# A change to a kernel

A Trainium2 kernel in raw Bass. Each change is traced through the code before it is run; then its result is given, and at the end why.

## The inputs

From the reference program:

~~~python
kernel_name = 'mk_xattn_ffn_d1_seqx_r4_7d4b97'
~~~

The reference program's inputs, by name, type and shape:

~~~text
x: float32 [4, 1024, 256]
ctx_1024: float32 [4, 77, 256]
mask_BxS2_bk0: bool [4, 77]
L0_xattn_Wq: float32 [256, 256]
L0_xattn_bq: float32 [256]
L0_xattn_Wk: float32 [256, 256]
L0_xattn_bk: float32 [256]
L0_xattn_Wv: float32 [256, 256]
L0_xattn_bv: float32 [256]
L0_xattn_Wo: float32 [256, 256]
L0_xattn_bo: float32 [256]
L0_ffn_Wr: float32 [256, 8]
L0_ffn_W1: float32 [8, 256, 1024]
L0_ffn_W2: float32 [8, 1024, 256]
~~~

## The kernel

This version passes the check below. Parts that the changes do not touch are left out, as marked.

~~~python
from contextlib import ExitStack
import numpy as np
import concourse.bass as bass
from concourse import mybir
from concourse.alu_op_type import AluOpType as ALU
F32 = mybir.dt.float32
BF16 = mybir.dt.bfloat16
I32 = mybir.dt.int32
U8 = mybir.dt.uint8
ACT = mybir.ActivationFunctionType
AX = mybir.AxisListType
P = 128
B, S, D = 4, 1024, 256
H = 16
DH = D // H
SK = 77
E, FF = 8, 1024
TOK = B * S
CAP = int(1.25 * TOK / E)
KD = D // P
HH = H // KD
HQ = HH // 2
TPG = 4
GT = TPG * P
NG = TOK // GT
GPB = S // GT
CH = -(-HH * SK // P)
PAD = (CH * P - HH * SK)
FC = FF // P
SC = CAP // P
MIN_TILES = 2
BANK = 512
ROW = D + 4
MEAN, RSTD, GATE, TOKEN = D, D + 1, D + 2, D + 3
EPS = 1e-5
MASKED = -3.0e38
FAR = 65536.0
GPI = 2
def wait(eng, sem, value):
    if isinstance(value, int) and value <= 0:
        return
    eng.wait_ge(sem, value)
class Stage:
    def __init__(self, pair, parity):
        self.pair, self.parity = pair, parity
    def count(self, per, more=0):
        if isinstance(self.pair, int):
            return per * (GPI * self.pair + self.parity) + more
        return self.pair * (GPI * per) + (per * self.parity + more)
    def turns(self, per, more=0):
        return self.pair * per + more
def pipeline(eng, step):
    def at(g):
        return Stage(g // GPI, g % GPI) if 0 <= g < NG else None
    def peeled(g):
        step(at(g + 1), at(g), at(g - 1), at(g - 2))
    for g in range(-1, GPI):
        peeled(g)
    with eng.Fori(1, NG // GPI - 1) as pair:
        for par in range(GPI):
            stages = []
            for lag in (-1, 0, 1, 2):
                q = (par - lag) % GPI
                stages.append(Stage(pair + (par - lag - q) // GPI, q))
            step(*stages)
    for g in range(NG - GPI, NG + 2):
        peeled(g)
def experts(eng, step):
    step(Stage(0, 0), Stage(0, 1))
    step(Stage(0, 1), Stage(1, 0))
    with eng.Fori(1, E // GPI - 1) as pair:
        step(Stage(pair, 0), Stage(pair, 1))
        step(Stage(pair, 1), Stage(pair + 1, 0))
    step(Stage(E // GPI - 1, 0), Stage(E // GPI - 1, 1))
    step(Stage(E // GPI - 1, 1), None)
def windows_of(tiles):
    windows = -(-tiles * P // BANK)
    return tiles * P // windows, windows
def skipped_too(c, tiles):
    return 1 if c < tiles - 1 else SC - tiles + 1
def xattn_moe(nc, x, ctxT, mask, wqT, bq, wkT, bk, wvT, bv, woT, bo, wr, w1, w2, out):
    ctx = ExitStack()
    with ctx:
        def sb(name, shape, dt=F32):
            return ctx.enter_context(nc.sbuf_tensor(name, shape, dt))
        def sem(name):
            return ctx.enter_context(nc.semaphore(name))
        slots_dram = nc.dram_tensor("slot_rows", (E * CAP, ROW), F32, kind="Internal").ap()
        ident = sb("ident", [P, P])
        before = sb("before", [P, P], BF16)
        ones = sb("ones", [P, P], BF16)
        headmask = sb("headmask", [P, HH])
        zeros = sb("zeros", [P, ROW])
        token_no = sb("token_no", [P, TOK // P])
        rank = sb("rank", [P, TPG, E])
        neg_half = sb("neg_half", [P, TPG])
        wq_sb = sb("wq_sb", [P, KD, D])
        wk_sb = sb("wk_sb", [P, KD, D])
        wv_sb = sb("wv_sb", [P, KD, D])
        wo_sb = sb("wo_sb", [P, KD, D])
        wr_sb = sb("wr_sb", [P, KD, P])
        bq_sb = sb("bq_sb", [P, KD])
        bk_sb = sb("bk_sb", [P, KD])
        bv_sb = sb("bv_sb", [P, D])
        bo_sb = sb("bo_sb", [P, D])
        ctx_sb = sb("ctx_sb", [P, KD, B * SK])
        mask_u8 = sb("mask_u8", [1, B * SK], U8)
        mask_row = sb("mask_row", [P, B, HQ * SK], BF16)
        x_sb = sb("x_sb", [P, TOK // P, D])
        kT = sb("kT", [P, KD, B * SK])
        kblk_mem = sb("kblk_mem", [P, B * KD * HH * SK])
        v_nat = sb("v_nat", [SK, B, D])
        vblk_mem = sb("vblk_mem", [P, B * KD * CH * P])
        v_now = sb("v_now", [P, KD * CH, P])
        xn = sb("xn", [P, TPG, D])
        xnT = sb("xnT", [P, KD, GT])
        qT = [sb(f"qT{i}", [P, KD, GT]) for i in range(GPI)]
        probs = [sb(f"probs{i}", [P, H * SK + PAD]) for i in range(2)]
        rowmax = sb("rowmax", [P, 2, H])
        sums = sb("sums", [P, TPG, H])
# ... lines 121 to 128 left out
        base = sb("base", [P, TPG, D])
# ... lines 130 to 155 left out
        kflat = kblk_mem[:, :].rearrange("p (b m c) -> p b m c", b=B, m=KD)
# ... lines 157 to 172 left out
        sc_ps = ctx.enter_context(nc.psum_tensor("sc_ps", [P, 4, 512], F32))
        pt = [ctx.enter_context(nc.psum_tensor(f"pt{i}", [P, 512], F32)) for i in range(2)]
        wk = [ctx.enter_context(nc.psum_tensor(f"wk{i}", [P, 512], F32)) for i in range(2)]
        scores = sc_ps[:, :, 0:HQ * SK].rearrange("p q (h k) -> p q h k", h=HQ)
        kv_loaded = sem("kv_loaded")
# ... lines 178 to 186 left out
        y_sent = [sem(f"y_sent{i}") for i in range(GPI)]
        consts_set = sem("consts_set")
        consts_cut = sem("consts_cut")
        mask_ready = sem("mask_ready")
        kT_ps = sem("kT_ps")
        kT_ready = sem("kT_ready")
        kblk_ready = sem("kblk_ready")
        v_ps = sem("v_ps")
        v_nat_ready = sem("v_nat_ready")
# ... lines 196 to 199 left out
        rstd1_step = sem("rstd1_step")
        rstd1_ready = sem("rstd1_ready")
        xn_ready = sem("xn_ready")
        xb_ready = sem("xb_ready")
        xnT_ps = sem("xnT_ps")
        xnT_ready = sem("xnT_ready")
        q_ps = sem("q_ps")
        q_ready = sem("q_ready")
        scores_ready = sem("scores_ready")
        rowmax_ready = sem("rowmax_ready")
        shifted = sem("shifted")
        probs_ready = sem("probs_ready")
        sums_ready = sem("sums_ready")
        rsum_ready = sem("rsum_ready")
        probsT_ps = sem("probsT_ps")
        probsT_ready = sem("probsT_ready")
        rsum_wide_ready = sem("rsum_wide_ready")
        rsumT_ps = sem("rsumT_ps")
        attn_ps = sem("attn_ps")
# ... lines 219 to 258 left out
        V_PARTS = KD * (HH + sum(1 for h in range(HH) if h * SK // P != ((h + 1) * SK - 1) // P))
        ATTN_W_LOADS = 5
        KV_LOADS = 6
        def group(s, j=0, n=TPG):
            if isinstance(s.pair, int):
                t = TPG * (GPI * s.pair + s.parity) + j
                return slice(t, t + n)
            return bass.ds(s.pair * (GPI * TPG) + (TPG * s.parity + j), n)
        def by_tiles(eng, e, body):
            if isinstance(e.pair, int):
                n = GPI * e.pair + e.parity
                cell = tiles_used[0:1, n:n + 1]
            else:
                cell = tiles_used[0:1, bass.ds(e.pair * GPI + e.parity, 1)]
            used = eng.value_load(cell, min_val=MIN_TILES, max_val=SC)
            for tiles in range(MIN_TILES, SC + 1):
                with eng.If(used == tiles):
                    body(tiles)
        block = ctx.enter_context(nc.Block())
        waits_passed = sem("waits_passed")
        def wait_alone(eng, sem, value):
            wait(eng, sem, value)
            if not isinstance(value, int):
                eng.sem_inc(waits_passed, 1)
        @block.sync
        def _(sp):
            def load_x(s):
                wait(sp, x_loaded[s.parity], s.turns(16))
                sp.dma_start(x_sb[:, group(s), :], x_tiles[:, group(s), :]).then_inc(x_loaded[s.parity], 16)
            sp.sem_inc(base_stored, 16)
# ... lines 289 to 292 left out
            sp.dma_start(wo_sb[:, :, :], woT.rearrange("(k p) n -> p k n", p=P)).then_inc(w_attn_loaded, 16)
            sp.dma_start(bo_sb[:, :], bo.rearrange("(a n) -> a n", a=1).broadcast_to([P, D])).then_inc(w_attn_loaded, 16)
            sp.wait_ge(consts_set, 1)
            sp.dma_start(wr_sb[:, :, 0:E], wr.rearrange("(k p) e -> p k e", p=P)).then_inc(w_attn_loaded, 16)
            with sp.Fori(1, NG // GPI) as pair:
# ... lines 298 to 301 left out
            for h in range(HH):
                r = h * SK
                while r < (h + 1) * SK:
# ... lines 305 to 310 left out
                    r = end
            sp.wait_ge(consts_set, 1)
            sp.dma_start(slots_dram.rearrange("(p s) r -> p s r", p=P),
                         zeros[:, None, :].broadcast_to([P, E * CAP // P, ROW])).then_inc(slots_zeroed, 16)
            def load_weights(e, number):
                sp.dma_start(w1_sb[e.parity], w1[number].rearrange("e (k p) f -> p (e k) f", p=P)).then_inc(w_loaded[e.parity], 16)
                sp.dma_start(w2_sb[e.parity], w2[number].rearrange("e (c p) d -> p (e c) d", p=P)).then_inc(w_loaded[e.parity], 16)
            def step(nxt, cur, prev, old):
                number = GPI * old.pair + old.parity if old and isinstance(old.pair, int) else None
                if number == NG - 3:
                    sp.wait_ge(v_now_ready, B)
                    load_weights(Stage(0, 0), slice(0, 1))
                if number == NG - 2:
                    sp.wait_ge(scores_ready, TOK // P)
                    load_weights(Stage(0, 1), slice(1, 2))
                if number == NG - 1:
                    for par in range(GPI):
                        sp.wait_ge(rows_sent[par], 16 * TOK // P // GPI)
                    for par in range(GPI):
                        load_slots(Stage(0, par))
                if old:
                    wait(sp, base_ready, old.count(1, 2))
                    sp.dma_start(out_tiles[:, group(old), :], base[:, :, :]).then_inc(base_stored, 16)
            def load_slots(e):
                if isinstance(e.pair, int):
                    n = (GPI * e.pair + e.parity) * CAP
                    src = slots_dram[n:n + CAP, :]
                else:
                    src = slots_dram[bass.ds(e.pair * (GPI * CAP) + e.parity * CAP, CAP), :]
                wait(sp, y_ready, e.count(SC, -SC))
                sp.dma_start(srow[e.parity], src.rearrange("(s p) r -> p s r", p=P)).then_inc(srow_loaded[e.parity], 16)
            pipeline(sp, step)
            with sp.Fori(1, E // GPI) as pair:
                for par in range(GPI):
                    e = Stage(pair, par)
                    load_slots(e)
                    wait(sp, y_ps, e.count(SC, -SC))
                    load_weights(e, bass.ds(pair * GPI + par, 1))
            sp.wait_ge(base_stored, 16 * (NG + 1))
        @block.gpsimd
        def _(pool):
            pool.sem_inc(rows_free, GPI)
            pool.sem_inc(scales_ready, 1)
            pool.memset(zeros[:, :], 0.0)
            pool.memset(wr_sb[:, :, :], 0.0).then_inc(consts_set, 1)
            pool.memset(ident[:, :], 1.0)
            pool.memset(before[:, :], 1.0)
            pool.memset(ones[:, :], 1.0)
            pool.memset(headmask[:, :], 1.0)
            pool.memset(taken[:, :], 0.0).then_inc(taken_ready, 1)
            pool.memset(neg_half[:, :], -0.5)
            for q in probs:
                pool.memset(q[:, H * SK:], 0.0)
            pool.memset(mask_row[:, :, :], 0.0).then_inc(consts_set, 1)
            pool.wait_ge(consts_set, 2)
            pool.affine_select(out=ident[:, :], in_=ident[:, :], compare_op=ALU.is_equal, fill=0.0,
                               base=0, pattern=[[-1, P]], channel_multiplier=1)
            pool.affine_select(out=before[:, :], in_=before[:, :], compare_op=ALU.is_gt, fill=0.0,
                               base=0, pattern=[[1, P]], channel_multiplier=-1)
            pool.iota(token_no[:, :], [[P, TOK // P]], base=1, channel_multiplier=1,
                      allow_small_or_imprecise_dtypes=True)
            pool.iota(rank[:, :, :], [[0, TPG], [-1, E]], base=E, channel_multiplier=0,
                      allow_small_or_imprecise_dtypes=True)
            pool.affine_select(out=headmask[:, :], in_=headmask[:, :], compare_op=ALU.is_ge, fill=0.0,
                               base=0, pattern=[[-DH, HH]], channel_multiplier=1).then_inc(consts_cut, 1)
# ... lines 376 to 378 left out
            def inverse_std(s, var, moments, y, yy, result, step, steps, mv):
                def then(k, ins):
                    ins.then_inc(step, 1)
                    (wait_alone if k == 4 else wait)(pool, step, s.count(steps, k))
                wait_alone(pool, moments, s.count(1, 1))
                then(1, pool.tensor_scalar(var[:, :], mv[:, :, 1], EPS, None, ALU.add))
                then(2, pool.tensor_tensor(y[:, :], var[:, :], neg_half[:, :], ALU.pow))
                then(3, pool.tensor_tensor(yy[:, :], y[:, :], y[:, :], ALU.mult))
                then(4, pool.tensor_tensor(yy[:, :], yy[:, :], var[:, :], ALU.mult))
                then(5, pool.tensor_scalar(yy[:, :], yy[:, :], -0.5, 1.5, ALU.mult, ALU.add))
                return pool.tensor_tensor(result, y[:, :], yy[:, :], ALU.mult)
            def rstd_first(s):
                wait(pool, xn_ready, s.count(1))
                inverse_std(s, var1, moments1, y1, yy1, rstd1[:, :], rstd1_step, 5, mv1).then_inc(rstd1_ready, 1)
            def spread_rsum(s):
                wait(pool, rsum_ready, s.count(1, 1))
                wait_alone(pool, rsumT_ps, s.count(KD))
                pool.tensor_copy(rsum_wide[:, :, :].rearrange("p t (h d) -> p t h d", h=H),
                                 rsum[:, :, :, None].broadcast_to([P, TPG, H, DH])).then_inc(rsum_wide_ready, 1)
            def add_output_bias(s):
                wait(pool, xn_ready, s.count(1, 1))
                pool.tensor_tensor(x_sb[:, group(s), :], x_sb[:, group(s), :],
                                   bo_sb[:, None, :].broadcast_to([P, TPG, D]), ALU.add).then_inc(xb_ready, 1)
            def second_rstd(s):
                r = rows[s.parity]
                inverse_std(s, var2, moments2, y2, yy2, rstd2[:, :], rstd2_step, 8, mv2).then_inc(rstd2_step, 1)
                wait_alone(pool, rstd2_step, s.count(8, 6))
                pool.tensor_copy(r[:, :, RSTD], rstd2[:, :]).then_inc(rstd2_step, 1)
                pool.tensor_copy(r[:, :, MEAN], mv2[:, :, 0]).then_inc(rstd2_step, 1)
            def base_scales(s):
                r = rows[s.parity]
                wait_alone(pool, base_ready, s.count(1, 1))
                pool.tensor_scalar(drop[:, :], keep[:, :], 1.0, None, ALU.subtract).then_inc(base_step, 1)
                pool.wait_ge(base_step, s.count(2, 1))
                pool.tensor_tensor(drs[:, :], drop[:, :], r[:, :, RSTD], ALU.mult).then_inc(base_step, 1)
                wait_alone(pool, base_step, s.count(2, 2))
                pool.tensor_scalar(scale_b[:, :], drs[:, :], -1.0, 1.0, ALU.mult, ALU.add)
                pool.tensor_tensor(shift_b[:, :], drs[:, :], r[:, :, MEAN], ALU.mult).then_inc(scales_ready, 1)
            def dispatch(s):
                wait_alone(pool, route_ready, s.count(1, 1))
                for j in range(TPG):
                    pool.indirect_dma_start(slots_dram, bass.IndirectOffsetOnAxis(ap=slot[s.parity][:, j:j + 1], axis=0),
                                            rows[s.parity][:, j, :], None, bounds_check=E * CAP - 1,
                                            oob_is_err=False).then_inc(rows_sent[s.parity], 16)
            def step(nxt, cur, prev, old):
                if prev and old is None:
                    pool.wait_ge(slots_zeroed, 16)
                if prev:
                    spread_rsum(prev)
                if nxt:
                    rstd_first(nxt)
                if cur is None and nxt:
                    for b in range(B):
                        for m in range(KD):
                            if b == 0 and m == 0:
                                pool.wait_ge(kT_ready, KD)
                            pool.tensor_tensor(
                                kblk[:, b, m, :, :],
                                kT[:, m, b * SK:(b + 1) * SK][:, None, :].broadcast_to([P, HH, SK]),
                                headmask[:, :][:, :, None].broadcast_to([P, HH, SK]), ALU.mult).then_inc(kblk_ready, 1)
                    pool.memset(vblk_mem[:, :], 0.0).then_inc(vblk_zeroed, 1)
                    pool.wait_ge(w_attn_loaded, 16 * ATTN_W_LOADS)
                if nxt:
                    add_output_bias(nxt)
                if prev:
                    second_rstd(prev)
                if old:
                    dispatch(old)
                    base_scales(old)
                    wait(pool, rows_sent[old.parity], old.turns(16 * TPG, 16 * TPG))
                    pool.sem_inc(rows_free, 1)
            pipeline(pool, step)
            pool.wait_ge(base_stored, 16 * (NG + 1))
            def send_rows(e, following):
                for c in range(SC):
                    if c == 0:
                        wait(pool, dest_ready, e.count(1, 1))
                    wait_alone(pool, y_ready, e.count(SC, c + 1))
                    pool.indirect_dma_start(out_rows, bass.IndirectOffsetOnAxis(ap=dest[e.parity][:, c:c + 1], axis=0),
                                            y_sb[e.parity][:, c, :], None, bounds_check=TOK - 1,
                                            oob_is_err=False).then_inc(y_sent[e.parity], 16)
            experts(pool, send_rows)
            for par in range(GPI):
                pool.wait_ge(y_sent[par], 16 * SC * E // GPI)
        @block.scalar
        def _(act):
            act.dma_start(ctx_sb[:, :, :], ctxT.rearrange("(k p) n -> p k n", p=P)).then_inc(kv_loaded, 16)
            act.dma_start(wk_sb[:, :, :], wkT.rearrange("(k p) n -> p k n", p=P)).then_inc(kv_loaded, 16)
            act.dma_start(bk_sb[:, :], bk[:, :]).then_inc(kv_loaded, 16)
            act.dma_start(wv_sb[:, :, :], wvT.rearrange("(k p) n -> p k n", p=P)).then_inc(kv_loaded, 16)
            act.dma_start(bv_sb[:, :], bv.rearrange("(a n) -> a n", a=1).broadcast_to([P, D])).then_inc(kv_loaded, 16)
            act.dma_start(mask_u8[:, :], mask.rearrange("(a b) k -> a (b k)", a=1)).then_inc(kv_loaded, 16)
            act.sem_inc(base_ready, 1)
            act.wait_ge(w_attn_loaded, 16 * ATTN_W_LOADS)
            def copy_xnT(s):
                for e in range(KD):
                    wait(act, xnT_ps, s.count(KD, e + 1))
                    act.copy(xnT[:, e, :], wk[e][:, :]).then_inc(xnT_ready, 1)
            def bias_queries(s):
                for m in range(KD):
                    wait(act, q_ps, s.count(KD, m + 1))
                    act.activation(qT[s.parity][:, m, :], wk[m][:, :], ACT.Identity,
                                   bias=bq_sb[:, m:m + 1]).then_inc(q_ready, 1)
            def exponentials(s, j):
                wait(act, shifted, s.count(TPG, j + 1))
                act.activation(probs[j % 2][:, 0:H * SK], probs[j % 2][:, 0:H * SK], ACT.Exp).then_inc(probs_ready, 1)
            def copy_probsT(s, j):
                for r, (c0, n) in enumerate(((0, 4), (4, 4), (8, 2))):
                    wait(act, probsT_ps, s.count(3 * TPG, 3 * j + r + 1))
                    act.copy(probsT[s.parity][:, c0:c0 + n, j * P:(j + 1) * P],
                             pt[r % 2][:, 0:n * P].rearrange("p (c q) -> p c q", c=n)).then_inc(probsT_ready, 1)
            def copy_attn(s, m):
                wait(act, attn_ps, s.count(KD, m + 1))
                wait(act, attnT_ready, s.count(KD, m - 1))
                act.copy(attnU[:, m, :], wk[0][:, :]).then_inc(attnU_ready, 1)
            def place_values(s):
                if isinstance(s.pair, int):
                    src = vblk[:, s.pair, :, :]
                else:
                    src = vblk[:, bass.ds(s.pair, 1), :, :].rearrange("p b c n -> p (b c) n")
                wait(act, v_placed, 16 * V_PARTS)
                wait(act, attn_ps, s.count(KD))
                act.copy(v_now[:, :, :], src).then_inc(v_now_ready, 1)
            def rows_without_expert(s):
                wait(act, scales_ready, s.count(1, 2))
                wait(act, base_stored, s.count(16, 16))
                for j in range(TPG):
                    last = act.activation(base[:, j, :], rows[s.parity][:, j, 0:D], ACT.Identity,
                                          bias=shift_b[:, j:j + 1], scale=scale_b[:, j:j + 1])
                last.then_inc(base_ready, 1)
            def copy_tT(s):
                for k in range(KD):
                    wait(act, tT_ps, s.count(KD, k + 1))
                    act.copy(tT[:, k, :], wk[k][:, :]).then_inc(tT_ready, 1)
            def step(nxt, cur, prev, old):
                if old:
                    copy_tT(old)
                if prev:
                    copy_probsT(prev, TPG - 1)
                if cur:
                    exponentials(cur, 0)
                if prev:
                    copy_attn(prev, 0)
                if old:
                    wait(act, lgT_ps, old.count(1, 1))
                    act.copy(lgT[:, :], wk[1][:, :]).then_inc(lgT_ready, 1)
                if cur:
                    copy_probsT(cur, 0)
                    exponentials(cur, 1)
                if prev:
                    copy_attn(prev, 1)
                if old:
                    wait(act, lsh_ready, old.count(1, 1))
                    act.activation(lexp[:, :, :], lsh[:, :, :], ACT.Exp).then_inc(lexp_ready, 1)
                if cur:
                    copy_probsT(cur, 1)
                    exponentials(cur, 2)
                if nxt:
                    copy_xnT(nxt)
                if cur:
                    copy_probsT(cur, 2)
                    exponentials(cur, 3)
                if nxt:
                    bias_queries(nxt)
                if cur and cur.parity == 0:
                    place_values(cur)
                if old:
                    rows_without_expert(old)
            pipeline(act, step)
            def copy_tT_slots(e):
                wait(act, tT_slots_ps, e.count(3, 1))
                act.copy(tT_slots[:, 0, 0:4 * P], pt[0][:, :]).then_inc(tT_slots_ready, 1)
                wait(act, tT_slots_ps, e.count(3, 2))
                act.copy(tT_slots[:, 1, 0:4 * P], pt[1][:, :]).then_inc(tT_slots_ready, 1)
                wait(act, tT_slots_ps, e.count(3, 3))
                act.copy(tT_slots[:, :, 4 * P:5 * P],
                         pt[0][:, 0:KD * P].rearrange("p (k s) -> p k s", k=KD)).then_inc(tT_slots_ready, 1)
            copy_tT_slots(Stage(0, 0))
            act.wait_ge(tiles_ready, 1)
            def rectify_hidden(e, following):
                def rectify(tiles):
                    n, windows = windows_of(tiles)
                    for f in range(0, FC, 3 - windows):
                        part = windows * f
                        wait(act, hidden_ps, e.count(2 * FC, 2 // windows * (part + 1)))
                        act.activation(hidden[:, f, 0:n], sc_ps[:, part % 4, 0:n],
                                       ACT.Relu).then_inc(hidden_ready[0], 3 - windows)
                by_tiles(act, e, rectify)
                if following:
                    copy_tT_slots(following)
            experts(act, rectify_hidden)
        @block.vector
        def _(dve):
            dve.wait_ge(kv_loaded, 16 * KV_LOADS)
            dve.wait_ge(consts_set, 2)
            dve.tensor_scalar(mask_row[0:1, :, :].rearrange("p b (h k) -> p b h k", h=HQ),
                              mask_u8[:, :].rearrange("p (b k) -> p b k", b=B)[:, :, None, :].broadcast_to([1, B, HQ, SK]),
                              MASKED, None, ALU.mult).then_inc(mask_ready, 1)
            for m in range(KD):
                dve.wait_ge(kT_ps, m + 1)
                dve.tensor_scalar(kT[:, m, :], wk[m][:, 0:B * SK], bk_sb[:, m:m + 1], float(DH) ** -0.5,
                                  ALU.add, ALU.mult).then_inc(kT_ready, 1)
            for i in range(B // 2):
                dve.wait_ge(v_ps, i + 1)
                dve.tensor_tensor(v_nat[:, 2 * i:2 * i + 2, :], pt[i][0:SK, :].rearrange("p (b n) -> p b n", b=2),
                                  bv_sb[0:SK, None, :].broadcast_to([SK, 2, D]), ALU.add).then_inc(v_nat_ready, 1)
            def first_moments(s):
                wait(dve, x_loaded[s.parity], s.turns(16, 16))
                wait(dve, moments1, s.count(1))
                for j in range(TPG):
                    last = dve.bn_stats(bn1[:, j, :], x_sb[:, group(s, j, 1), :].rearrange("p a d -> p (a d)"))
                last.then_inc(bn1_done, 1)
                wait_alone(dve, bn1_done, s.count(1, 1))
                for j in range(TPG):
                    last = dve.bn_aggr(mv1[:, j, :], bn1[:, j, :])
                last.then_inc(moments1, 1)
            def first_norm(s):
                wait(dve, rstd1_ready, s.count(1, 1))
                wait(dve, xnT_ps, s.count(KD))
                for j in range(TPG):
                    last = dve.tensor_scalar(xn[:, j:j + 1, :], x_sb[:, group(s, j, 1), :], mv1[:, j, 0:1], rstd1[:, j:j + 1],
                                             ALU.subtract, ALU.mult)
                last.then_inc(xn_ready, 1)
            def shift_scores(s, j):
                m = rowmax[:, j % 2, :]
                wait(dve, scores_ready, s.count(TPG, j + 1))
                dve.tensor_reduce(m, scores, AX.X, ALU.max).then_inc(rowmax_ready, 1)
                wait(dve, rowmax_ready, s.count(TPG, j + 1))
                wait(dve, probsT_ps, s.count(3 * TPG, 3 * (j - 1)))
                dve.tensor_tensor(probs[j % 2][:, 0:H * SK].rearrange("p (q h k) -> p q h k", q=4, h=HQ), scores,
                                  m.rearrange("p (q h) -> p q h", q=4)[:, :, :, None].broadcast_to([P, 4, HQ, SK]),
                                  ALU.subtract).then_inc(shifted, 1)
            def sum_probs(s, j):
                wait(dve, probs_ready, s.count(TPG, j + 1))
                if j == 0:
                    wait(dve, rsum_ready, s.count(1))
                dve.tensor_reduce(sums[:, j, :], probs[j % 2][:, 0:H * SK].rearrange("p (h k) -> p h k", h=H),
                                  AX.X, ALU.add).then_inc(sums_ready, 1)
            def invert_sums(s):
                wait(dve, sums_ready, s.count(TPG, TPG))
                wait(dve, rsum_wide_ready, s.count(1))
                dve.reciprocal(rsum[:, :, :], sums[:, :, :]).then_inc(rsum_ready, 1)
            def normalise_attn(s, m):
                wait(dve, attnU_ready, s.count(KD, m + 1))
                wait(dve, rsumT_ps, s.count(KD, m + 1))
                wait(dve, proj_ps, s.count(2))
                dve.tensor_tensor(attnT[:, m, :], attnU[:, m, :], pt[1 - m][:, :], ALU.mult).then_inc(attnT_ready, 1)
            def add_residual(s):
                r = rows[s.parity]
                wait(dve, xb_ready, s.count(1, 1))
                wait(dve, rows_free, s.count(1, 1))
                wait(dve, base_ready, s.count(1))
                for h in range(2):
                    wait(dve, proj_ps, s.count(2, h + 1))
                    dve.tensor_tensor(r[:, 2 * h:2 * h + 2, 0:D], wk[h][:, :].rearrange("p (t d) -> p t d", t=2),
                                      x_sb[:, group(s, 2 * h, 2), :], ALU.add).then_inc(x1_ready, 1)
            def second_moments(s):
                r = rows[s.parity]
                wait(dve, x1_ready, s.count(2, 2))
                wait(dve, t_ready, s.count(1))
                for j in range(TPG):
                    last = dve.bn_stats(bn2[:, j, :], r[:, j, 0:D])
                last.then_inc(bn2_done, 1)
                wait_alone(dve, bn2_done, s.count(1, 1))
                for j in range(TPG):
                    last = dve.bn_aggr(mv2[:, j, :], bn2[:, j, :])
                last.then_inc(moments2, 1)
            def second_norm(s):
                r = rows[s.parity]
                wait(dve, rstd2_step, s.count(8, 8))
                wait(dve, tT_ps, s.count(KD))
                for j in range(TPG):
                    last = dve.tensor_scalar(t_sb[:, j, :], r[:, j, 0:D], r[:, j, MEAN:MEAN + 1], r[:, j, RSTD:RSTD + 1],
                                             ALU.subtract, ALU.mult)
                last.then_inc(t_ready, 1)
            def choose(s):
                def then(k, ins):
                    ins.then_inc(choice_step, 1)
                    dve.wait_ge(choice_step, s.count(3, k))
# ... lines 658 to 667 left out
            def place(s):
                def then(k, ins):
                    ins.then_inc(place_step, 1)
                    dve.wait_ge(place_step, s.count(3, k))
                r = rows[s.parity]
                wait(dve, prefix_ps, s.count(1, 1))
                dve.tensor_tensor(posm[:, :, :], wk[1][:, 0:TPG * E].rearrange("p (t e) -> p t e", t=TPG),
                                  onehot[:, :, :], ALU.mult).then_inc(posm_ready, 1)
                dve.tensor_reduce(group_taken[:, :], onehot[:, :, :].rearrange("p t e -> p e t"), AX.X, ALU.add)
                wait(dve, lexp_ready, s.count(1, 1))
                dve.tensor_reduce(esum[:, :], lexp[:, :, :], AX.X, ALU.add)
                wait(dve, scales_ready, s.count(1, 1))
                then(1, dve.tensor_scalar(first[:, :], cmax[:, :], float(-CAP), float(E * CAP), ALU.mult, ALU.add))
                dve.tensor_tensor(taken[:, :], taken[:, :], group_taken[:, :], ALU.add).then_inc(taken_ready, 1)
                dve.reciprocal(pmax[:, :], esum[:, :])
                then(2, dve.tensor_reduce(pos[:, :], posm[:, :, :], AX.X, ALU.add))
                dve.tensor_scalar(keep[:, :], pos[:, :], float(CAP), None, ALU.is_lt)
                dve.tensor_scalar(past[:, :], pos[:, :], float(CAP), FAR, ALU.is_ge, ALU.mult)
                then(3, dve.tensor_tensor(slotf[:, :], first[:, :], pos[:, :], ALU.add))
                dve.tensor_tensor(slot[s.parity][:, :], slotf[:, :], past[:, :], ALU.add)
                dve.tensor_tensor(r[:, :, GATE], pmax[:, :], keep[:, :], ALU.mult)
                dve.tensor_copy(r[:, :, TOKEN], token_no[:, group(s)]).then_inc(route_ready, 1)
            def step(nxt, cur, prev, old):
                if cur:
                    shift_scores(cur, 0)
                if prev:
                    sum_probs(prev, TPG - 1)
                    invert_sums(prev)
                if nxt:
                    first_moments(nxt)
                if cur:
                    shift_scores(cur, 1)
                    sum_probs(cur, 0)
                if prev:
                    normalise_attn(prev, 0)
                if old:
                    choose(old)
                if prev:
                    normalise_attn(prev, 1)
                if nxt:
                    first_norm(nxt)
                if cur:
                    shift_scores(cur, 2)
                    sum_probs(cur, 1)
                if old:
                    place(old)
                if prev:
                    add_residual(prev)
                    second_moments(prev)
                if cur:
                    shift_scores(cur, 3)
                    sum_probs(cur, 2)
                if prev:
                    second_norm(prev)
            pipeline(dve, step)
            def normalise_slots(e):
                r = srow[e.parity]
                wait(dve, srow_loaded[e.parity], e.turns(16, 16))
                wait(dve, tT_slots_ps, e.count(3))
                for c in range(SC):
                    last = dve.tensor_scalar(t_slots[:, c, :], r[:, c, 0:D], r[:, c, MEAN:MEAN + 1], r[:, c, RSTD:RSTD + 1],
                                             ALU.subtract, ALU.mult)
                last.then_inc(t_slots_ready, 1)
                wait(dve, y_sent[e.parity], e.turns(16 * SC))
                wait(dve, dest_ready, e.count(1))
                dve.tensor_scalar(empty[:, :], r[:, :, TOKEN], 0.0, FAR, ALU.is_equal, ALU.mult).then_inc(empty_ready, 1)
                dve.wait_ge(empty_ready, e.count(1, 1))
                dve.scalar_tensor_tensor(dest[e.parity][:, :], r[:, :, TOKEN], -1.0, empty[:, :],
                                         ALU.add, ALU.add).then_inc(dest_ready, 1)
            dve.wait_ge(totals_ps, 1)
            tiles_before = None
            for i, full in enumerate(range(MIN_TILES, SC)):
# ... lines 740 to 742 left out
                else:
                    dve.wait_ge(tiles_step, i)
                    last = dve.scalar_tensor_tensor(result[:, :], wk[0][:, 0:E], float(full * P), tiles_before[:, :],
                                                    ALU.is_gt, ALU.add)
                last.then_inc(tiles_ready if full == SC - 1 else tiles_step, 1)
                tiles_before = result
            dve.wait_ge(tiles_ready, 1)
            normalise_slots(Stage(0, 0))
            def expert_step(e, following):
                def rectify_and_weigh(tiles):
                    n, windows = windows_of(tiles)
                    for f in range(2 - windows, FC, 3 - windows):
# ... lines 755 to 758 left out
                        dve.tensor_scalar(hidden[:, f, (windows - 1) * n:windows * n], sc_ps[:, part % 4, 0:n],
                                          0.0, None, ALU.max).then_inc(hidden_ready[1], 3 - windows)
                    for c in range(tiles):
                        wait(dve, y_ps, e.count(SC, c + 1))
                        dve.scalar_tensor_tensor(y_sb[e.parity][:, c, :], wk[(SC * e.parity + c) % 2][:, 0:D],
                                                 srow[e.parity][:, c, GATE:GATE + 1], srow[e.parity][:, c, 0:D],
                                                 ALU.mult, ALU.add).then_inc(y_ready, skipped_too(c, tiles))
                by_tiles(dve, e, rectify_and_weigh)
            experts(dve, expert_step)
        @block.tensor
        def _(pe):
            pe.wait_ge(kv_loaded, 16 * KV_LOADS)
            for m in range(KD):
                for k in range(KD):
# ... lines 773 to 776 left out
                for k in range(KD):
                    last = pe.matmul(pt[b // 2][0:SK, (b % 2) * D:(b % 2 + 1) * D], ctx_sb[:, k, b * SK:(b + 1) * SK],
                                     wv_sb[:, k, :], start=(k == 0), stop=(k == KD - 1))
                if b % 2:
                    last.then_inc(v_ps, 1)
            pe.wait_ge(consts_cut, 2)
            pe.wait_ge(kT_ready, KD)
            pe.wait_ge(v_nat_ready, B // 2)
            pe.wait_ge(w_attn_loaded, 16 * ATTN_W_LOADS)
            pe.wait_ge(mask_ready, 1)
            def transpose_xn(s):
                wait(pe, xn_ready, s.count(1, 1))
                wait(pe, x1_ready, s.count(2, -2))
                wait(pe, q_ready, s.count(KD))
                for k in range(KD):
                    for j in range(TPG):
                        last = pe.transpose(wk[k][:, j * P:(j + 1) * P], xn[:, j, k * P:(k + 1) * P], ident[:, :])
                    last.then_inc(xnT_ps, 1)
            def queries(s):
                wait(pe, xnT_ready, s.count(KD, KD))
                for m in range(KD):
                    for k in range(KD):
                        last = pe.matmul(wk[m][:, :], wq_sb[:, k, m * P:(m + 1) * P], xnT[:, k, :],
                                         start=(k == 0), stop=(k == KD - 1))
                    last.then_inc(q_ps, 1)
            def score(s, j):
                if j == 0:
                    wait(pe, q_ready, s.count(KD, KD))
                if isinstance(s.pair, int):
                    mrow, krow = mask_row[:, s.pair, :], kflat[:, s.pair, :, :]
                else:
                    mrow = mask_row[:, bass.ds(s.pair, 1), :].rearrange("p b c -> p (b c)")
                    krow = kflat[:, bass.ds(s.pair, 1), :, :].rearrange("p b m c -> p (b m) c")
                wait(pe, shifted, s.count(TPG, j))
                for q in range(4):
                    m, c = q // 2, (q % 2) * HQ * SK
                    pe.matmul(sc_ps[:, q, 0:HQ * SK], ones[:, :], mrow, start=True, stop=False)
                    last = pe.matmul(sc_ps[:, q, 0:HQ * SK], qT[s.parity][:, m, j * P:(j + 1) * P],
                                     krow[:, m, c:c + HQ * SK], start=False, stop=True)
                last.then_inc(scores_ready, 1)
            def transpose_probs(s, j):
                wait(pe, probs_ready, s.count(TPG, j + 1))
                if j == 1:
                    wait(pe, attnT_ready, s.count(KD))
                for r, (c0, n) in enumerate(((0, 4), (4, 4), (8, 2))):
                    wait(pe, probsT_ready, s.count(3 * TPG, 3 * j + (1 if r == 2 else 0)))
                    for i in range(n):
                        m, c = (c0 + i) // CH, (c0 + i) % CH
                        at = m * HH * SK + c * P
                        last = pe.transpose(pt[r % 2][:, i * P:(i + 1) * P], probs[j % 2][:, at:at + P], ident[:, :])
                    last.then_inc(probsT_ps, 1)
            def transpose_rsum(s, running):
                wait(pe, rsum_wide_ready, s.count(1, 1))
                wait(pe, probsT_ready, s.count(3 * TPG, 3 * TPG + (3 if running else 0)))
                for m in range(KD):
                    for j in range(TPG):
                        last = pe.transpose(pt[1 - m][:, j * P:(j + 1) * P], rsum_wide[:, j, m * P:(m + 1) * P], ident[:, :])
                    last.then_inc(rsumT_ps, 1)
            def weigh_values(s, m):
                if m == 0:
                    wait(pe, probsT_ready, s.count(3 * TPG, 3 * TPG))
                    wait(pe, v_now_ready, s.turns(1, 1))
                    wait(pe, tT_ready, s.count(KD))
                else:
                    wait(pe, attnU_ready, s.count(KD, 1))
                for c in range(CH):
                    last = pe.matmul(wk[0][:, :], v_now[:, m * CH + c, :], probsT[s.parity][:, m * CH + c, :],
                                     start=(c == 0), stop=(c == CH - 1))
                last.then_inc(attn_ps, 1)
            def project(s):
                wait(pe, attnT_ready, s.count(KD, KD))
                for h in range(2):
                    if h == 1:
                        wait(pe, posm_ready, s.count(1))
                    for j in range(2):
                        for m in range(KD):
                            last = pe.matmul(wk[h][:, j * D:(j + 1) * D], attnT[:, m, (2 * h + j) * P:(2 * h + j + 1) * P],
                                             wo_sb[:, m, :], start=(m == 0), stop=(m == KD - 1))
                    last.then_inc(proj_ps, 1)
            def transpose_t(s, ahead):
                wait(pe, t_ready, s.count(1, 1))
                wait(pe, q_ready, s.count(KD, KD + ahead * KD))
                for k in range(KD):
                    for j in range(TPG):
                        last = pe.transpose(wk[k][:, j * P:(j + 1) * P], t_sb[:, j, k * P:(k + 1) * P], ident[:, :])
                    last.then_inc(tT_ps, 1)
            def router_logits(s):
                wait(pe, tT_ready, s.count(KD, KD))
                for k in range(KD):
                    last = pe.matmul(wk[1][:, :], wr_sb[:, k, :], tT[:, k, :], start=(k == 0), stop=(k == KD - 1))
                last.then_inc(lgT_ps, 1)
            def transpose_logits(s):
                wait(pe, lgT_ready, s.count(1, 1))
                for j in range(TPG):
                    last = pe.transpose(wk[1][:, j * P:(j + 1) * P], lgT[:, j * P:(j + 1) * P], ident[:, :])
                last.then_inc(logits_ps, 1)
            def count_before(s):
                wait(pe, onehot_ready, s.count(1, 1))
                wait(pe, taken_ready, s.count(1, 1))
                dst = wk[1][:, 0:TPG * E]
                pe.matmul(dst, before[:, :], onehot[:, :, :], start=True, stop=False)
                for j in range(TPG):
                    pe.matmul(wk[1][:, j * E:(j + 1) * E], ones[:, :], taken[:, :], start=False, stop=False)
                for j in range(1, TPG):
                    for i in range(j):
                        last = pe.matmul(wk[1][:, j * E:(j + 1) * E], ones[:, :], onehot[:, i, :], start=False,
                                         stop=(j == TPG - 1 and i == j - 1))
                last.then_inc(prefix_ps, 1)
            def step(nxt, cur, prev, old):
                if cur:
                    if cur.parity == 0:
                        wait(pe, kblk_ready, cur.turns(KD, KD))
                    score(cur, 0)
                if old:
                    transpose_t(old, 2 if cur else 1 if prev else 0)
                if prev:
                    transpose_probs(prev, TPG - 1)
                    weigh_values(prev, 0)
                if old:
                    router_logits(old)
                if cur:
                    score(cur, 1)
                    transpose_probs(cur, 0)
                if old:
                    transpose_logits(old)
                if prev:
                    transpose_rsum(prev, cur is not None)
                    weigh_values(prev, 1)
                if cur:
                    score(cur, 2)
                if old:
                    count_before(old)
                if cur:
                    transpose_probs(cur, 1)
                if prev:
                    project(prev)
                if cur:
                    score(cur, 3)
                if nxt:
                    transpose_xn(nxt)
                if cur:
                    transpose_probs(cur, 2)
                if nxt:
                    queries(nxt)
            pipeline(pe, step)
            def transpose_slots(e):
# ... lines 923 to 931 left out
                last.then_inc(tT_slots_ps, 1)
            pe.wait_ge(taken_ready, NG + 1)
            pe.wait_ge(x1_ready, 2 * NG)
            pe.matmul(wk[0][:, 0:E], ones[:, :], taken[:, :], start=True, stop=True).then_inc(totals_ps, 1)
            transpose_slots(Stage(0, 0))
            pe.wait_ge(tiles_ready, 1)
            def expert_step(e, following):
                def products(tiles):
# ... lines 940 to 953 left out
                    for c in range(tiles):
# ... lines 955 to 958 left out
                        last.then_inc(y_ps, skipped_too(c, tiles))
                wait(pe, w_loaded[e.parity], e.turns(32, 32))
                wait(pe, tT_slots_ready, e.count(3, 3))
                by_tiles(pe, e, products)
            experts(pe, expert_step)
def kernel(x, ctx_1024, mask_BxS2_bk0, L0_xattn_Wq, L0_xattn_bq, L0_xattn_Wk, L0_xattn_bk, L0_xattn_Wv, L0_xattn_bv,
# ... lines 965 to 979 left out
    args = [nc.dram_tensor(name, a.shape, mybir.dt.from_np(a.dtype), kind="ExternalInput").ap() for name, a in arrays.items()]
    args.append(nc.dram_tensor("out_x", (B, S, D), F32, kind="ExternalOutput").ap())
# ... lines 982 to 985 left out
~~~

## The check

Each version is built for the chip and then run in the instruction-level simulator with its race detector on. The run must end, and the outputs must be finite and agree with the reference within bounds. A version can fail by a data race, a semaphore race, a deadlock, NaN or inf, wrong values, a read of memory that it has not written, or a refusal by the build. The simulator fills memory that was never written with NaN and refuses most reads of bytes that still belong to an earlier tile.

## Change 1, to the kernel above

~~~diff
--- before.py
+++ after.py
@@ -104,8 +104,8 @@
         bv_sb = sb("bv_sb", [P, D])
         bo_sb = sb("bo_sb", [P, D])
         ctx_sb = sb("ctx_sb", [P, KD, B * SK])
-        mask_u8 = sb("mask_u8", [1, B * SK], U8)
-        mask_row = sb("mask_row", [P, B, HQ * SK], BF16)
+        mask_u8 = sb("mask_u8", [P, B * SK], U8)
+        mask_add = sb("mask_add", [P, B, SK])
         x_sb = sb("x_sb", [P, TOK // P, D])
         kT = sb("kT", [P, KD, B * SK])
         kblk_mem = sb("kblk_mem", [P, B * KD * HH * SK])
@@ -206,6 +206,7 @@
         q_ps = sem("q_ps")
         q_ready = sem("q_ready")
         scores_ready = sem("scores_ready")
+        masked = sem("masked")
         rowmax_ready = sem("rowmax_ready")
         shifted = sem("shifted")
         probs_ready = sem("probs_ready")
@@ -361,7 +362,7 @@
             pool.memset(neg_half[:, :], -0.5)
             for q in probs:
                 pool.memset(q[:, H * SK:], 0.0)
-            pool.memset(mask_row[:, :, :], 0.0).then_inc(consts_set, 1)
+            pool.sem_inc(consts_set, 1)
             pool.wait_ge(consts_set, 2)
             pool.affine_select(out=ident[:, :], in_=ident[:, :], compare_op=ALU.is_equal, fill=0.0,
                                base=0, pattern=[[-1, P]], channel_multiplier=1)
@@ -440,11 +441,12 @@
                     pool.wait_ge(w_attn_loaded, 16 * ATTN_W_LOADS)
                 if nxt:
                     add_output_bias(nxt)
-                if prev:
-                    second_rstd(prev)
                 if old:
                     dispatch(old)
                     base_scales(old)
+                if prev:
+                    second_rstd(prev)
+                if old:
                     wait(pool, rows_sent[old.parity], old.turns(16 * TPG, 16 * TPG))
                     pool.sem_inc(rows_free, 1)
             pipeline(pool, step)
@@ -467,7 +469,7 @@
             act.dma_start(bk_sb[:, :], bk[:, :]).then_inc(kv_loaded, 16)
             act.dma_start(wv_sb[:, :, :], wvT.rearrange("(k p) n -> p k n", p=P)).then_inc(kv_loaded, 16)
             act.dma_start(bv_sb[:, :], bv.rearrange("(a n) -> a n", a=1).broadcast_to([P, D])).then_inc(kv_loaded, 16)
-            act.dma_start(mask_u8[:, :], mask.rearrange("(a b) k -> a (b k)", a=1)).then_inc(kv_loaded, 16)
+            act.dma_start(mask_u8[:, :], mask.rearrange("(a b) k -> a (b k)", a=1).broadcast_to([P, B * SK])).then_inc(kv_loaded, 16)
             act.sem_inc(base_ready, 1)
             act.wait_ge(w_attn_loaded, 16 * ATTN_W_LOADS)
             def copy_xnT(s):
@@ -511,10 +513,10 @@
                     wait(act, tT_ps, s.count(KD, k + 1))
                     act.copy(tT[:, k, :], wk[k][:, :]).then_inc(tT_ready, 1)
             def step(nxt, cur, prev, old):
+                if prev:
+                    copy_probsT(prev, TPG - 1)
                 if old:
                     copy_tT(old)
-                if prev:
-                    copy_probsT(prev, TPG - 1)
                 if cur:
                     exponentials(cur, 0)
                 if prev:
@@ -542,7 +544,9 @@
                     bias_queries(nxt)
                 if cur and cur.parity == 0:
                     place_values(cur)
-                if old:
+                if nxt is None and cur is None and prev is None:
+                    rows_without_expert(Stage(NG // GPI - 1, 0))
+                if old and (cur or prev is None):
                     rows_without_expert(old)
             pipeline(act, step)
             def copy_tT_slots(e):
@@ -570,9 +574,7 @@
         @block.vector
         def _(dve):
             dve.wait_ge(kv_loaded, 16 * KV_LOADS)
-            dve.wait_ge(consts_set, 2)
-            dve.tensor_scalar(mask_row[0:1, :, :].rearrange("p b (h k) -> p b h k", h=HQ),
-                              mask_u8[:, :].rearrange("p (b k) -> p b k", b=B)[:, :, None, :].broadcast_to([1, B, HQ, SK]),
+            dve.tensor_scalar(mask_add[:, :, :], mask_u8[:, :].rearrange("p (b k) -> p b k", b=B),
                               MASKED, None, ALU.mult).then_inc(mask_ready, 1)
             for m in range(KD):
                 dve.wait_ge(kT_ps, m + 1)
@@ -582,6 +584,7 @@
                 dve.wait_ge(v_ps, i + 1)
                 dve.tensor_tensor(v_nat[:, 2 * i:2 * i + 2, :], pt[i][0:SK, :].rearrange("p (b n) -> p b n", b=2),
                                   bv_sb[0:SK, None, :].broadcast_to([SK, 2, D]), ALU.add).then_inc(v_nat_ready, 1)
+            dve.wait_ge(mask_ready, 1)
             def first_moments(s):
                 wait(dve, x_loaded[s.parity], s.turns(16, 16))
                 wait(dve, moments1, s.count(1))
@@ -601,12 +604,18 @@
                 last.then_inc(xn_ready, 1)
             def shift_scores(s, j):
                 m = rowmax[:, j % 2, :]
+                row = probs[j % 2][:, 0:H * SK].rearrange("p (q h k) -> p q h k", q=4, h=HQ)
+                if isinstance(s.pair, int):
+                    add = mask_add[:, s.pair, :]
+                else:
+                    add = mask_add[:, bass.ds(s.pair, 1), :].rearrange("p b k -> p (b k)")
                 wait(dve, scores_ready, s.count(TPG, j + 1))
-                dve.tensor_reduce(m, scores, AX.X, ALU.max).then_inc(rowmax_ready, 1)
+                wait(dve, probsT_ps, s.count(3 * TPG, 3 * (j - 1)))
+                dve.tensor_tensor(row, scores, add[:, None, None, :].broadcast_to([P, 4, HQ, SK]), ALU.add).then_inc(masked, 1)
+                wait(dve, masked, s.count(TPG, j + 1))
+                dve.tensor_reduce(m, row, AX.X, ALU.max).then_inc(rowmax_ready, 1)
                 wait(dve, rowmax_ready, s.count(TPG, j + 1))
-                wait(dve, probsT_ps, s.count(3 * TPG, 3 * (j - 1)))
-                dve.tensor_tensor(probs[j % 2][:, 0:H * SK].rearrange("p (q h k) -> p q h k", q=4, h=HQ), scores,
-                                  m.rearrange("p (q h) -> p q h", q=4)[:, :, :, None].broadcast_to([P, 4, HQ, SK]),
+                dve.tensor_tensor(row, row, m.rearrange("p (q h) -> p q h", q=4)[:, :, :, None].broadcast_to([P, 4, HQ, SK]),
                                   ALU.subtract).then_inc(shifted, 1)
             def sum_probs(s, j):
                 wait(dve, probs_ready, s.count(TPG, j + 1))
@@ -708,9 +717,10 @@
                     first_norm(nxt)
                 if cur:
                     shift_scores(cur, 2)
+                if old:
+                    place(old)
+                if cur:
                     sum_probs(cur, 1)
-                if old:
-                    place(old)
                 if prev:
                     add_residual(prev)
                     second_moments(prev)
@@ -783,7 +793,6 @@
             pe.wait_ge(kT_ready, KD)
             pe.wait_ge(v_nat_ready, B // 2)
             pe.wait_ge(w_attn_loaded, 16 * ATTN_W_LOADS)
-            pe.wait_ge(mask_ready, 1)
             def transpose_xn(s):
                 wait(pe, xn_ready, s.count(1, 1))
                 wait(pe, x1_ready, s.count(2, -2))
@@ -803,16 +812,14 @@
                 if j == 0:
                     wait(pe, q_ready, s.count(KD, KD))
                 if isinstance(s.pair, int):
-                    mrow, krow = mask_row[:, s.pair, :], kflat[:, s.pair, :, :]
+                    krow = kflat[:, s.pair, :, :]
                 else:
-                    mrow = mask_row[:, bass.ds(s.pair, 1), :].rearrange("p b c -> p (b c)")
                     krow = kflat[:, bass.ds(s.pair, 1), :, :].rearrange("p b m c -> p (b m) c")
-                wait(pe, shifted, s.count(TPG, j))
+                wait(pe, masked, s.count(TPG, j))
                 for q in range(4):
                     m, c = q // 2, (q % 2) * HQ * SK
-                    pe.matmul(sc_ps[:, q, 0:HQ * SK], ones[:, :], mrow, start=True, stop=False)
                     last = pe.matmul(sc_ps[:, q, 0:HQ * SK], qT[s.parity][:, m, j * P:(j + 1) * P],
-                                     krow[:, m, c:c + HQ * SK], start=False, stop=True)
+                                     krow[:, m, c:c + HQ * SK], start=True, stop=True)
                 last.then_inc(scores_ready, 1)
             def transpose_probs(s, j):
                 wait(pe, probs_ready, s.count(TPG, j + 1))
@@ -883,14 +890,15 @@
                                          stop=(j == TPG - 1 and i == j - 1))
                 last.then_inc(prefix_ps, 1)
             def step(nxt, cur, prev, old):
-                if cur:
-                    if cur.parity == 0:
-                        wait(pe, kblk_ready, cur.turns(KD, KD))
+                if cur and cur.parity == 0:
+                    wait(pe, kblk_ready, cur.turns(KD, KD))
+                if prev:
+                    transpose_probs(prev, TPG - 1)
+                if old:
+                    transpose_t(old, 2 if cur else 1 if prev else 0)
+                if cur:
                     score(cur, 0)
-                if old:
-                    transpose_t(old, 2 if cur else 1 if prev else 0)
-                if prev:
-                    transpose_probs(prev, TPG - 1)
+                if prev:
                     weigh_values(prev, 0)
                 if old:
                     router_logits(old)
~~~

### Trace

1. Hunks in order.
- `mask_u8` becomes [P, 308] U8; `mask_row` is replaced by `mask_add` [P, B, SK] fp32. New semaphore `masked`.
- Pool: the `mask_row` memset and its `consts_set` increment become `pool.sem_inc(consts_set, 1)`.
- Pool step: `dispatch(old)` and `base_scales(old)` move ahead of `second_rstd(prev)`.
- ACT: the mask DMA broadcasts to 128 partitions; `copy_probsT(prev, 3)` goes before `copy_tT(old)`; `rows_without_expert` of group 6 is deferred to the last step.
- DVE: writes `mask_add` and waits `mask_ready`; `shift_scores` becomes add, max, subtract on `probs[j % 2]`; `place(old)` goes before `sum_probs(cur, 1)`.
- PE: the `mask_ready` wait and the mask matmul go; `score` waits on `masked`, `start=True, stop=True`; the step begins `transpose_probs(prev, 3)`, `transpose_t(old)`, `score(cur, 0)`.

2. Constants. NG = 4096/512 = 8, HH = 8, HQ = 4, HQ*SK = 308. Step g has nxt = g+1, cur = g, prev = g-1, old = g-2, for g = -1 to 9.

3. `consts_set`. Before the change it got two increments, each on a memset's completion: `pool.memset(wr_sb[:, :, :], 0.0).then_inc(consts_set, 1)` and the `mask_row` memset, the last of the block. The second now comes from `pool.sem_inc`, which is attached to no engine instruction. The Trainium skill, "PSUM — Partial Sum Buffer", states that a sequencer-only instruction waits only for earlier instructions to be dispatched, not completed, so such an increment is no completion signal. The two increments are therefore unordered: the `sem_inc` can land before the memset's.

4. The waits on value 1. SP runs `sp.wait_ge(consts_set, 1)` before `sp.dma_start(wr_sb[:, :, 0:E], ...)` and again before the DMA that reads `zeros`. Can the bare increment meet this wait? Yes: value 1 is reached either by the `wr_sb` memset finishing or by the `sem_inc`. In the second case the memset may still be writing `wr_sb[:, :, 0:8]` when the DMA writes it. The printed SP lines before the wait are `sp.sem_inc` and DMA issues, none of which orders against Pool; lines 289 to 292 are left out. This is a wait that two different increments can meet, at the very start of the kernel.

5. The wait on value 2. `pool.wait_ge(consts_set, 2)` now passes once the `wr_sb` memset is done and the `sem_inc` has fired. It no longer covers the memsets of `ident`, `before`, `ones`, `headmask`, `neg_half` or the `probs` pads. The next instruction, `affine_select(out=ident, in_=ident)`, reads what `pool.memset(ident[:, :], 1.0)` writes. `taken_ready` is incremented by a later memset, but Pool does not wait on it here. The Trainium skill, "GPSIMD Engine Reference", says consecutive Pool instructions are no barrier and a core starts the next one when its own share ends; each core here touches its own 16 partitions, yet no completion wait joins the write to the read. This is an unordered write and read of `ident`, `before` and `headmask`, met at about the same moment as step 4.

6. Mask path. `dve.wait_ge(kv_loaded, 96)` covers all six loads, the mask included. A broadcast source is a repeated read, each destination byte named once. `mask_add` is written whole and `dve.wait_ge(mask_ready, 1)` precedes the pipeline. The index `s.pair` is the batch, since GPB = 2 = GPI. A score plus -3.0e38 stays finite, and subtracting the row maximum leaves it finite; `Exp` gives 0. PE no longer reads the mask, so its dropped wait guarded nothing it still uses.

7. New `shift_scores`. The add has one PSUM input (`scores`) and one SBUF input, which is legal. For global tile n = 4g + j: it waits `scores_ready` ≥ n+1, increments `masked` to n+1, waits for it, reduces, waits `rowmax_ready` ≥ n+1, subtracts in place. `score` for tile n waits `masked` ≥ n, the add of tile n-1, now the only reader of that tile's scores in `sc_ps`. At n = 0 the wait is 0 and skipped; at n = 31 it is 31. The overwrite of `probs[j % 2]` waits `probsT_ps` ≥ 12g + 3(j-1), the transposes of tile n-2 (j = 2, g = 0: 3). Its other earlier reader is `sum_probs` of tile n-2 on DVE. For tile j = 2, `sum_probs(cur, 0)` precedes it with `normalise_attn` or `first_norm` between; for j = 0, `sum_probs(cur, 2)` of the step before, with `second_norm(prev)` between except at g = 0, where step 0 ends on `sum_probs(cur, 2)` and step 1 starts with the add into `probs[0]`. The old code had the max reduce and a wait on it in between; now the add follows directly, a write after a read in the same FIFO queue. That is a possible finding, far later than step 4. Each bank of `sc_ps` gets one matmul with `start=True`, so accumulation is sound.

8. PE and ACT reorder. `transpose_probs(prev, 3)` needs `exponentials(prev, 3)` and `copy_probsT(prev, 2)` from the previous step, and for r = 2 the first copy of `copy_probsT(prev, 3)`, now first on ACT. `transpose_t(old)` needs `t_ready` and `q_ready` from the previous step. `score(cur, 0)` follows, then ACT's `exponentials(cur, 0)` after `copy_tT`. No cycle forms.

9. Pool reorder. `dispatch(old)` waits `route_ready` from `place(old)`, which waits `scales_ready` ≥ old+1, given in the previous step. `base_scales(old)` waits `base_ready` ≥ old+1. `add_residual(prev)` waits `rows_free` ≥ prev+1, which is 2 plus the groups released up to g-3, so g at step g against a need of g. `second_rstd(prev)` then follows DVE's `second_moments`. That closes.

10. Deferred `rows_without_expert(6)`. In step 8, cur is None and prev = 7, so it is skipped; step 9 runs groups 6 and 7. `base_ready` stands at 7 after group 5. `add_residual(7)` needs 7 and `base_scales(6)` needs 7. `base_scales(7)` needs 8, given by group 6 at the end of ACT's step 9, whose earlier work (`copy_tT(7)`, `lgT`, `lexp`) does not depend on it. Group 7 waits `base_stored` ≥ 128, the store of group 6. SP in step 8 waits `scores_ready` 32 and `base_ready` ≥ 8, then stores. `place(7)` waits `scales_ready` ≥ 8, from `base_scales(6)`. No deadlock, and `scale_b` is overwritten only after group 6 read it. Whether `srow` aliases `rows` is in lines left out.

11. Weighing. The pipeline changes hold up by count. The faults lie in the prologue and exist on every schedule: `consts_set` receives one completion increment and one bare increment, unordered. SP's wait at 1 can be met by either (step 4), ranked first, because the ambiguity exists once the `sem_inc` is issued, which precedes the `affine_select` on Pool's queue. The memset-to-`affine_select` access (step 5) is a close second and would show as a data race. The forecast is a semaphore race on `consts_set`.

Verdict before the run: it fails with a semaphore race (chance of passing: 5 in 100).

### Result

The version failed with a data race.

~~~text
RaceCondition: Single-core race (core 0)
READ(ident) without proper synchronization with prior op WRITE(ident) which is Pool instruction #7, but this READ is only synchronized with Pool instructions through #6.
Prior Instruction I-227 :  PL Memset out=[dt.float32@ident_set:[[128, 128], [1, 128]]] mode=Const constant=1065353216 
Current Instruction I-237 :  PL TensorScalarAffineSelect wait:S[consts_set]>=2 out=[dt.float32@ident_set:[[128, 128], [1, 128]]] in=[R[Pool_zero], dt.float32@ident_set:[[128, 128], [1, 128]]] base=0 pattern=[[-1, 128]] channel_multiplier=1 compare_op=AluOpType.is_equal fill_value=nan 
~~~

## Trying a fix

Step 5 found it: memset I-227 (Pool #7) writes `ident`, I-237 reads it, and the bare `consts_set` increment orders Pool only through #6. The last memset must carry that increment. Step 7's uncovered overwrite of `probs` is the same slip: it needs a wait on `sums_ready`.

~~~diff
--- before.py
+++ after.py
@@ -362,6 +362,6 @@
             pool.memset(neg_half[:, :], -0.5)
             for q in probs:
-                pool.memset(q[:, H * SK:], 0.0)
-            pool.sem_inc(consts_set, 1)
+                last = pool.memset(q[:, H * SK:], 0.0)
+            last.then_inc(consts_set, 1)
             pool.wait_ge(consts_set, 2)
             pool.affine_select(out=ident[:, :], in_=ident[:, :], compare_op=ALU.is_equal, fill=0.0,
@@ -612,4 +612,5 @@
                 wait(dve, scores_ready, s.count(TPG, j + 1))
                 wait(dve, probsT_ps, s.count(3 * TPG, 3 * (j - 1)))
+                wait(dve, sums_ready, s.count(TPG, j - 1))
                 dve.tensor_tensor(row, scores, add[:, None, None, :].broadcast_to([P, 4, HQ, SK]), ALU.add).then_inc(masked, 1)
                 wait(dve, masked, s.count(TPG, j + 1))
~~~

Value 2 again follows the last Pool memset, so `ident`, `before` and `headmask` are complete before `affine_select`. Before tile n the new wait asks for n-1 sums, and `sum_probs` of tile n-2 stands earlier in the vector queue, so it cannot deadlock. The remaining risk is a fault in the reordered steps or behind the left-out lines; the counts in steps 8 to 10 hold, so a pass is likely. Chance of passing: 82 in 100.

The patched version passed the check.

The run confirms the completion increment on the last memset; the patched version was not run on a chip. The try's "the bare `consts_set` increment orders Pool only through #6" is wrong: order through #6 comes from the completion increment of the `wr_sb` memset, and the bare increment vouches for the completion of no memset. The patch cures the fault and keeps all the change set out to do. "The last memset must carry" is too strong: for the reported pair, an increment on the `ident` memset would do. "It needs a wait on `sums_ready`" is unproven: no run tested that hunk alone. It denies each add any overlap with the sum two tiles back.

## Why change 1 failed

A wait covers an engine's earlier write only if an increment it counts fires on the completion of that write or of a later one in the queue, or is itself ordered after such a completion. Before the change that increment rode on the `mask_row` memset, the last of the block, so the wait covered every earlier memset.

For `ident` the chip harm is unsettled. The Trainium skill, "GPSIMD Engine Reference", reports stale reads where a different core wrote the partitions; here each core rereads its own 16. Nothing in the printed code stops the bare increment from meeting `sp.wait_ge(consts_set, 1)` before the `wr_sb` memset ends. Eight further memsets are dispatched between that memset and the `sem_inc`, and Pool's queue is 8 deep, so whether a chip can show it is unsettled.

The trace in hindsight. Step 5 found the reported pair: "an unordered write and read of `ident`, `before` and `headmask`". Step 11 ranked it second, behind step 4's semaphore race, "because the ambiguity exists once the `sem_inc` is issued". That assumed the check reports at the increment. The printed code favours step 5: the `affine_select` stands right after `pool.wait_ge(consts_set, 2)` and is unordered on every schedule, whereas step 4's wait stands on SP's queue, behind DMA issues. That this decided which fault was reported is inferred. No run shows the semaphore race; the patched version removes it too, since both increments now ride on memsets.

Step 7 called the add into `probs[j % 2]` after `sum_probs` a possible finding. It listed j = 2 and j = 0 only: in step 0, with `prev` and `old` None, `sum_probs(cur, 1)` is also followed directly by the add of `shift_scores(cur, 3)` into `probs[1]`. The patched version does not leave it open: its wait on `sums_ready` covers every j. Whether it would have been reported was not run. Step 11's "The pipeline changes hold up by count" passed over this finding: in step 0 no count that the add waited for covered that sum. The counts of steps 9 and 10 recount correctly.

To carry over. When a deleted instruction carried a `.then_inc` and a bare `sem_inc` takes its place, list the earlier reads and writes that each wait on that semaphore no longer covers. Rank first the uncovered access that follows the wait on the same queue, ahead of an ambiguous wait on another engine that is likely reached later, as SP's wait behind its DMA issues is here.
